# A change to a kernel

A Trainium2 kernel in raw Bass for eight cores. Each change is traced through the code before it is run; then its result is given, and at the end why.

## The inputs

The reference program's inputs, by name, type and shape, before any split over the cores:

~~~text
L0_attn_x: float32 [4, 1024, 128]
L0_attn_Wq: float32 [128, 128]
L0_attn_Wk: float32 [128, 128]
L0_attn_Wv: float32 [128, 128]
L0_attn_Wo: float32 [128, 128]
L0_attn_bo: float32 [128]
L0_attn_rel_emb: float32 [17]
L0_ffn_W_in: float32 [128, 128]
L0_ffn_b_in: float32 [128]
L0_ffn_W_gate: float32 [128, 8]
L0_ffn_b_gate: float32 [8]
L0_ffn_W1: float32 [8, 128, 512]
L0_ffn_b1: float32 [8, 512]
L0_ffn_W2: float32 [8, 512, 128]
L0_ffn_b2: float32 [8, 128]
L0_ffn_W_out: float32 [128, 128]
L0_ffn_b_out: float32 [128]
~~~

## The kernel

This version passes the check below. Parts that the changes do not touch are left out, as marked.

~~~python
from contextlib import ExitStack
import concourse.bass as bass
from concourse import mybir
F32 = mybir.dt.float32
BF16 = mybir.dt.bfloat16
I32 = mybir.dt.int32
ALU = mybir.AluOpType
ACT = mybir.ActivationFunctionType
AXX = mybir.AxisListType.X
P = 128
CORES = 8
BATCH = 4
SEQ = 1024
TILES = SEQ // P
QS = TILES // 2
CHUNK = 512
TPC = CHUNK // P
EXPERTS = 8
HID = 512
HT = HID // P
# ... lines 21 to 36 left out
def columns(*widths):
    at, out = 0, {}
    for name, n in widths:
        out[name] = slice(at, at + n)
# ... lines 41 to 44 left out
P1, P1_ALL = columns(("w_in", P), ("w_gate", EXPERTS), ("b_in", 1), ("b_gate", EXPERTS), ("b1", EXPERTS * HT),
# ... lines 46 to 66 left out
def build(nc, x, k1, p1, p2, w1, w2, out):
    ctx = ExitStack()
    with ctx:
        def sb(name, shape, dt=F32):
            return ctx.enter_context(nc.sbuf_tensor(name, shape, dt))
        def sem(name):
            return ctx.enter_context(nc.semaphore(name))
        PS = ctx.enter_context(nc.psum_tensor("PS", [P, 8, CHUNK], F32))
        bank = [PS[:, i, :] for i in range(8)]
        X = sb("X", [P, TILES, P])
# ... lines 77 to 86 left out
        w2_hi, w2_lo = (weights[:, k, :].rearrange("p (e t d) -> p e t d", e=EXPERTS, t=HT) for k in (2, 3))
        stage_km = sb("stage_km", [P, 2 * W_PART])
        stage = stage_km[:].rearrange("p (w n) -> p w n", w=2)
        w2_turned = stage[:, 1, :].rearrange("p (e t h) -> p e t h", e=EXPERTS, t=HT)
# ... lines 91 to 98 left out
        shared = sb("shared", [P, (EXPERTS + HT) * CHUNK])
        shared_at = [0]
        def part_of_shared(*shape):
# ... lines 102 to 104 left out
            first = shared_at[0]
            shared_at[0] += n
            return shared[:, first:first + n].rearrange(f"p ({' '.join(names)}) -> p {' '.join(names)}",
                                                        **dict(zip(names, shape)))
        mid32 = part_of_shared(HT, CHUNK)
        mid_hi, mid_lo = sb("mid_hi", [P, 2, HT, CHUNK], BF16), sb("mid_lo", [P, 2, HT, CHUNK], BF16)
# ... lines 111 to 124 left out
        Kfull = [sb("Kfull", [P, GROUPS, CHUNK], BF16), mid_hi[:, 0, :, :]]
        RING = 4
        shared_at[0] = 0
        T = part_of_shared(RING, 4, BAND)
        cs, turned = part_of_shared(2, CHUNK), part_of_shared(CHUNK)
        mxp = sb("mxp", [P, RING, 4, 3])
        M4 = sb("M4", [P, RING, P], BF16)
        nmax, nmr = sb("nmax", [P, RING, 4]), sb("nmr", [P, RING, 4])
        PT = sb("PT", [P, RING, 4, P])
        rec = sb("rec", [P, 4 * QS])
        ctxn = xnT[:, 1, :]
        s_x = [sem(f"x_loaded{c}") for c in range(2)]
        s_k1, s_p1, s_p2 = sem("constants_loaded"), sem("first_parameters_loaded"), sem("parameters_loaded")
        s_st1 = [sem(f"w1_staged{k}") for k in range(PIECES)]
        s_st2 = [sem(f"w2_staged{k}") for k in range(PIECES)]
        s_hi, s_lo = sem("w1_hi_ready"), sem("w1_lo_ready")
        s_fold, s_hi2, s_lo2 = sem("w2_folded"), sem("w2_hi_ready"), sem("w2_lo_ready")
        s_vc = sem("vector_chain")
        s_bf = sem("bf16_constants_ready")
        s_b2full, s_b2sum, s_b2hi, s_b2 = (sem("b2_" + n) for n in ("folded", "summed", "hi_ready", "ready"))
# ... lines 145 to 150 stand in the diff
                "lg_ready", "rt_d", "rt_e", "route_ready", "rT_full", "rT_ready", "b2_full", "b2_added",
                "up_full", "mid32_ready", "hi_act", "hi_dve", "lo_dve", "lo_pool", "dn_full", "added")}
        F = {1: ffn_semaphores(1), 2: ffn_semaphores(2)}
        a = {s_: sem("attn_" + s_) for s_ in (
            "xn_ready", "tr_full", "hi_ready", "lo_ready", "x_biased", "pr_full", "pr_hi", "pr_done", "k_ready",
            "k_first", "k_second", "v_full", "v_ready", "nmax_ready", "m_chain", "m4_ready", "nm_ready", "mt_full", "mt_done", "td_ready", "s_full",
            "exp_done", "pv_done", "cs_ready", "ctxn_ready",
            "o_full", "x_added")}
        b_full = [sem(f"attn_b_full{u}") for u in range(2)]
        b_free = [sem(f"attn_b_free{u}") for u in range(2)]
        block = ctx.enter_context(nc.Block())
        chain = [0]
        def gap(dve, ins):
            chain[0] += 1
            count = chain[0]
            ins.then_inc(s_vc, 1)
            yield
            dve.wait_ge(s_vc, count)
        def advance(steps, n):
            for _ in range(n):
                next(steps, None)
# ... lines 172 to 175 left out
        def wait_bank(pe, b):
            if reader[b] is not None:
                pe.wait_ge(*reader[b])
        def dve_layer_norm(dve, t0, tiles, xn_ready):
            ts = slice(t0, t0 + tiles)
            for t in range(t0, t0 + tiles):
                ins = dve.bn_stats(bn[:, t, :], X[:, t, :])
            yield from gap(dve, ins)
            for t in range(t0, t0 + tiles):
                ins = dve.bn_aggr(mv[:, t, :], bn[:, t, :])
            yield from gap(dve, ins)
            yield from gap(dve, dve.tensor_scalar(var_eps[:, ts], mv[:, ts, 1], LN_EPS, None, ALU.add))
            yield from gap(dve, dve.tensor_scalar(rstd[:].bitcast(I32)[:, ts], var_eps[:].bitcast(I32)[:, ts], -0.5, ROOT_GUESS,
                                        ALU.mult, ALU.add))
            for _ in range(NEWTON_STEPS):
                yield from gap(dve, dve.scalar_tensor_tensor(out=newton[:, ts], in0=rstd[:, ts], scalar=-0.5, in1=rstd[:, ts],
                                                   op0=ALU.mult, op1=ALU.mult))
                yield from gap(dve, dve.tensor_tensor(newton[:, ts], newton[:, ts], var_eps[:, ts], ALU.mult))
                yield from gap(dve, dve.scalar_tensor_tensor(out=rstd[:, ts], in0=newton[:, ts], scalar=1.5, in1=rstd[:, ts],
                                                   op0=ALU.add, op1=ALU.mult))
            for t in range(t0, t0 + tiles):
                dve.tensor_scalar(xn[:, t, :], X[:, t, :], mv[:, t, 0:1], rstd[:, t:t + 1],
                                  ALU.subtract, ALU.mult).then_inc(xn_ready, 1)
                yield
        def pe_transpose_tiles(pe, b, t0, tiles, xn_ready, seen, tr_full):
            wait_bank(pe, b)
            for k in range(tiles):
                pe.wait_ge(xn_ready, seen + k + 1)
                ins = pe.matmul(bank[b][:, P * k:P * (k + 1)], xn[:, t0 + k, :], ident, start=(k == 0), stop=True,
                                is_transpose=True, skip_group_check=True)
            ins.then_inc(tr_full, 1)
        PIECE = EPP * HID
        NEXT_PIECE = (0, 1, 4)
        def piece(k):
            return slice(k * PIECE, (k + 1) * PIECE)
# ... lines 211 to 213 left out
        def pool_w1_lo(pool, k):
            pool.wait_ge(s_hi, k + 1)
            for half in range(2):
                cols = slice(k * PIECE + half * PIECE // 2, k * PIECE + (half + 1) * PIECE // 2)
                ins = pool.tensor_tensor(weights[:, 1, cols], stage[:, 0, cols], weights[:, 0, cols], ALU.subtract)
# ... lines 219 to 221 left out
        def pe_fold(pe, e):
# ... lines 223 to 226 left out
            for ht in range(HT):
                ins = pe.matmul(bank[b][:, P * ht:P * (ht + 1)], w2_turned[:, e, ht, :], w_out, start=(ht == 0),
                                stop=True, skip_group_check=True)
            ins.then_inc(s_fold, 1)
            reader[b] = (s_lo2, e + 1)
        def act_fold(act, e):
            act.wait_ge(s_fold, e + 1)
            act.activation(w2_hi[:, e, :, :].rearrange("p t d -> p (t d)"), bank[fold_bank(e)], ACT.Identity,
                           scale=0.5).then_inc(s_hi2, 1)
        def dve_fold(dve, e):
            dve.wait_ge(s_hi2, e + 1)
            dve.scalar_tensor_tensor(out=w2_lo[:, e, :, :].rearrange("p t d -> p (t d)"), in0=bank[fold_bank(e)],
                                     scalar=0.5, in1=w2_hi[:, e, :, :].rearrange("p t d -> p (t d)"),
# ... lines 240 to 247 left out
            act.activation(b2_hi[:], b2o[:], ACT.Identity, scale=0.5).then_inc(s_b2hi, 1)
        def dve_fold_bias(dve):
            dve.wait_ge(s_b2full, 1)
            dve.tensor_tensor(b2o[:], bank[B2_BANK][0:PAIR, 0:P], b_out[0:PAIR, :], ALU.add).then_inc(s_b2sum, 1)
        def dve_fold_bias_lo(dve):
            dve.wait_ge(s_b2hi, 1)
            dve.scalar_tensor_tensor(out=b2_lo[:], in0=b2o[:], scalar=0.5, in1=b2_hi[:],
                                     op0=ALU.mult, op1=ALU.subtract).then_inc(s_b2, 1)
        CHUNKS = {1: ((0, TPC), (TPC, TPC)), 2: ((0, QS // 2), (QS // 2, QS // 2))}
        def tiles_of(n, c):
            t0, tiles = CHUNKS[n][c]
            return slice(t0, t0 + tiles)
        def tokens_of(n, c):
            t0, tiles = CHUNKS[n][c]
            return slice(P * t0, P * (t0 + tiles))
        def width_of(n, c):
# ... lines 264 to 271 stand in the diff
        def units_of(n, c, q, first, last):
            start = width_of(n, c) * (q % UNIT_BUFFERS[n])
            return mid32[:, first:last, start:start + width_of(n, c)]
        def wait_part(engine, n, kind, q, k):
            column = {"hi": 2, "lo": 3}[kind]
            who = PARTS[n][k][column]
            mine = [i for i, part in enumerate(PARTS[n]) if part[column] == who]
            engine.wait_ge(F[n][f"{kind}_{who}"], q * len(mine) + mine.index(k) + 1)
        def pe_ffn_transposes(pe, n, c):
            t0, tiles = CHUNKS[n][c]
            b = INPUT_BANKS[n, c][0]
            pe_transpose_tiles(pe, b, t0, tiles, F[n]["xn_ready"], normed(n, c) - tiles, F[n]["tr_full"])
            reader[b] = (F[n]["xnT_ready"], c + 1)
        def pe_ffn_hidden(pe, n, c):
            pe.wait_ge(F[n]["xnT_ready"], c + 1)
            b = INPUT_BANKS[n, c][1]
            wait_bank(pe, b)
            pe.matmul(bank[b][:, 0:width_of(n, c)], w_in, xnT[:, c, 0:width_of(n, c)], start=True,
                      stop=True).then_inc(F[n]["h_full"], 1)
            reader[b] = (F[n]["h32_ready"], c + 1)
        def pe_ffn_gate(pe, n, c):
            b = INPUT_BANKS[n, c][2]
            pe.wait_ge(F[n]["h32_ready"], c + 1)
            wait_bank(pe, b)
            for k in range(CHUNKS[n][c][1]):
                ins = pe.matmul(bank[b][:, EXPERTS * k:EXPERTS * (k + 1)], h32[:, c, P * k:P * (k + 1)],
                                w_gate, start=(k == 0), stop=True, skip_group_check=True)
            ins.then_inc(F[n]["lg_full"], 1)
            reader[b] = (F[n]["lg_ready"], c + 1)
        def ffn_pe(pe, n):
            f, CH = F[n], len(CHUNKS[n])
            def route_rows(c):
                t0, tiles = CHUNKS[n][c]
# ... lines 305 to 308 left out
                for k in range(tiles):
                    ins = pe.matmul(bank[7][0:PAIR, P * k:P * (k + 1)], route_pair[:, t0 + k, :], ident_bf[:],
                                    start=(k == 0), stop=True, skip_group_check=True)
                ins.then_inc(f["rT_full"], 1)
                reader[7] = (f["rT_ready"], c + 1)
            def bias_sum(c):
# ... lines 315 to 318 left out
                for k in range(CHUNKS[n][c][1]):
                    o, r = bank[6][:, P * k:P * (k + 1)], routeT[:, P * k:P * (k + 1)]
                    pe.matmul(o, r, b2_hi[:], start=(k == 0), stop=False, skip_group_check=True)
                    ins = pe.matmul(o, r, b2_lo[:], start=False, stop=True, skip_group_check=True)
                ins.then_inc(f["b2_full"], 1)
                reader[6] = (f["b2_added"], c + 1)
            def up(c, e):
                cols, width = tokens_of(n, c), width_of(n, c)
                if n == 1 and c == 0 and e % EPP == 0:
                    pe.wait_ge(s_lo, e // EPP + 1)
                if e == 0:
                    pe.wait_ge(f["hi_ready"], c + 1)
                    pe.wait_ge(f["lo_ready"], c + 1)
                for ht in range(HT):
                    i = (c * EXPERTS + e) * HT + ht
                    if i >= HT:
                        pe.wait_ge(f["hi_act" if n == 1 else "mid32_ready"], i + 1 - HT)
                    w_h, w_l = w1_hi[:, e, P * ht:P * (ht + 1)], w1_lo[:, e, P * ht:P * (ht + 1)]
                    pe.matmul(bank[ht][:, 0:width], w_h, t_hi[:, cols], start=True, stop=False)
                    pe.matmul(bank[ht][:, 0:width], w_h, t_lo[:, cols], start=False, stop=False)
# ... lines 339 to 359 stand in the diff
                pe.wait_ge(s_k1, 16)
                pe.wait_ge(s_p1, 16)
                pe_ffn_transposes(pe, n, 0)
                pe_ffn_hidden(pe, n, 0)
                pe_fold(pe, 0)
                pe_ffn_gate(pe, n, 0)
                pe_fold(pe, 1)
                pe_fold_bias(pe)
            for c in range(CH):
                for e in range(EXPERTS):
                    up(c, e)
                    if e == ROUTE_AT[n, c]:
                        route_rows(c)
                    if c and n == 1:
                        if e >= 5:
                            attn_pe_project(pe, 2 * (e - 5))
                    if e:
                        down(c, e - 1)
                    elif c:
                        down(0, EXPERTS - 1)
                    if n == 1 and c == 0 and e < EXPERTS - 2:
                        pe_fold(pe, e + 2)
                    if (n, c, e) == (1, 1, 3):
                        attn_pe_input(pe, 0)
                    if (n, c, e) == (2, 0, 1):
# ... lines 385 to 392 stand in the diff
            if n == 1:
                for i in BEHIND:
                    attn_pe_project(pe, i)
        def act_ffn_transposed(act, n, c):
            act.wait_ge(F[n]["tr_full"], c + 1)
            act.activation(xnT[:, c, 0:width_of(n, c)], bank[INPUT_BANKS[n, c][0]][:, 0:width_of(n, c)],
                           ACT.Identity).then_inc(F[n]["xnT_ready"], 1)
        def act_ffn_hidden_hi(act, n, c):
            act.wait_ge(F[n]["h32_ready"], c + 1)
            act.activation(t_hi[:, tokens_of(n, c)], h32[:, c, 0:width_of(n, c)],
                           ACT.Identity).then_inc(F[n]["hi_ready"], 1)
        def act_route_exp(act, n, c):
            ts = tiles_of(n, c)
            act.wait_ge(F[n]["rt_d"], c + 1)
            act.activation(rt2[:, ts], rt1[:, ts], ACT.Exp).then_inc(F[n]["rt_e"], 1)
        def ffn_act(act, n):
            f, CH = F[n], len(CHUNKS[n])
# ... lines 410 to 414 left out
                act.wait_ge(s_k1, 16)
                act.activation(ident_bf[:], ident, ACT.Identity)
                act.activation(neg_bf[:], neg, ACT.Identity).then_inc(s_bf, 1)
                act.wait_ge(s_p1, 16)
                act_ffn_transposed(act, n, 0)
                act_w1_hi(act, 0)
                act_ffn_hidden_hi(act, n, 0)
                act_fold(act, 0)
            for c in range(CH):
                for e in range(EXPERTS):
                    s, q = e % 2, c * EXPERTS + e
                    if n == 1 and c == 0 and e in NEXT_PIECE:
                        act_w1_hi(act, NEXT_PIECE.index(e) + 1)
                    if n == 1 and c == 0 and e < EXPERTS - 1:
                        act_fold(act, e + 1)
                    if e == ROUTE_AT[n, c] + 1:
# ... lines 431 to 437 stand in the diff
                            act_attention_weights(act, e)
                    if q >= 2:
                        act.wait_ge(f["dn_full"], q - 1)
                    width = width_of(n, c)
                    for k, (first, last, hi_by, _) in enumerate(PARTS[n]):
                        if q >= UNIT_BUFFERS[n]:
                            wait_part(act, n, "lo", q - UNIT_BUFFERS[n], k)
                        for ht in range(first, last):
                            act.wait_ge(f["up_full"], q * HT + ht + 1)
                            act.activation(units_of(n, c, q, ht, ht + 1)[:, 0, :], bank[ht][:, 0:width], ACT.Relu,
                                           bias=b1[:, HT * e + ht:HT * e + ht + 1]).then_inc(f["mid32_ready"], 1)
                            if n == 1:
                                act.activation(mid_hi[:, s, ht, 0:width], bank[ht][:, 0:width], ACT.Relu,
                                               bias=b1[:, HT * e + ht:HT * e + ht + 1]).then_inc(f["hi_act"], 1)
                        if n == 2 and hi_by == "act":
                            act.wait_ge(f["mid32_ready"], q * HT + last)
                            act.activation(mid_hi[:, s, first:last, 0:width], units_of(n, c, q, first, last),
# ... lines 455 to 465 stand in the diff
                            attn_act_input(act, 0)
                        if e >= 5:
                            attn_act_project(act, 2 * (e - 5))
                            attn_act_project(act, 2 * (e - 5) + 1)
            if n == 1:
                for i in BEHIND:
                    attn_act_project(act, i)
        def dve_ffn_hidden(dve, n, c):
            dve.wait_ge(F[n]["h_full"], c + 1)
            dve.tensor_scalar(h32[:, c, 0:width_of(n, c)], bank[INPUT_BANKS[n, c][1]][:, 0:width_of(n, c)], b_in, None,
                              ALU.add).then_inc(F[n]["h32_ready"], 1)
        def dve_ffn_hidden_lo(dve, n, c):
            cols = tokens_of(n, c)
            dve.wait_ge(F[n]["hi_ready"], c + 1)
            dve.tensor_tensor(t_lo[:, cols], h32[:, c, 0:width_of(n, c)], t_hi[:, cols],
                              ALU.subtract).then_inc(F[n]["lo_ready"], 1)
        def dve_ffn_gate(dve, n, c):
            tiles = CHUNKS[n][c][1]
            dve.wait_ge(F[n]["lg_full"], c + 1)
            dve.tensor_tensor(logits[:, tiles_of(n, c), :],
                              bank[INPUT_BANKS[n, c][2]][:, 0:tiles * EXPERTS].rearrange("p (t e) -> p t e", t=tiles),
                              b_gate.unsqueeze(1).to_broadcast([P, tiles, EXPERTS]),
                              ALU.add).then_inc(F[n]["lg_ready"], 1)
            dve.wait_ge(F[n]["lg_ready"], c + 1)
# ... lines 490 to 495 left out
        STEPS_TO_EXP = 12
        def route_weights(dve, n, c):
            ts = tiles_of(n, c)
            bc = [P, CHUNKS[n][c][1], EXPERTS]
            ordb = order.unsqueeze(1).to_broadcast(bc)
            lg, o1, o2, rm, rte = (v[:, ts, :] for v in (logits, oh1, oh2, rtmp, route))
            t1, t2, r1, r2 = (v[:, ts] for v in (top1, top2, rt1, rt2))
            yield from largest(dve, bc, ordb, lg, o1, t1, r1)
            yield from gap(dve, dve.scalar_tensor_tensor(out=rm, in0=o1, scalar=LOWEST, in1=lg,
                                                         op0=ALU.mult, op1=ALU.add))
            yield from largest(dve, bc, ordb, rm, o2, t2, r1)
            dve.tensor_tensor(r1, t2, t1, ALU.subtract).then_inc(F[n]["rt_d"], 1)
            yield
            dve.wait_ge(F[n]["rt_e"], c + 1)
            yield from gap(dve, dve.tensor_scalar(t1, r2, 1.0, None, ALU.add))
# ... lines 511 to 513 left out
            yield from gap(dve, dve.tensor_tensor(o2, o2, r2.unsqueeze(2).to_broadcast(bc), ALU.mult))
            yield from gap(dve, dve.tensor_tensor(rte, o1, o2, ALU.add))
            if n == 1 and c == 0:
                dve.wait_ge(s_zero, 1)
            yield from gap(dve, dve.tensor_copy(route_pair[:, ts, 0:EXPERTS], rte))
            dve.tensor_tensor(route_pair[:, ts, LOW_ROWS:PAIR], rte, route_pair[:, ts, 0:EXPERTS],
                              ALU.subtract).then_inc(F[n]["route_ready"], 1)
        def ffn_dve(dve, n):
            f, CH = F[n], len(CHUNKS[n])
            def parts(c, e, between, n_between):
                s, q = e % 2, c * EXPERTS + e
                if q >= 2:
                    dve.wait_ge(f["dn_full"], q - 1)
                width = width_of(n, c)
                for k, (first, last, hi_by, lo_by) in enumerate(PARTS[n]):
                    hi, lo = mid_hi[:, s, first:last, 0:width], mid_lo[:, s, first:last, 0:width]
                    units = units_of(n, c, q, first, last)
# ... lines 531 to 550 stand in the diff
                Xc = X[:, t0:t0 + tiles, :]
                dve.wait_ge(f["b2_full"], c + 1)
                dve.wait_ge(f["added"], c * EXPERTS + e)
                dve.tensor_tensor(Xc, bank[6][:, 0:P * tiles].rearrange("p (t d) -> p t d", t=tiles), Xc,
                                  ALU.add).then_inc(f["b2_added"], 1)
                dve.wait_ge(f["b2_added"], c + 1)
            if n == 1:
                dve.wait_ge(s_x[0], 16)
                finish(dve_layer_norm(dve, *CHUNKS[n][0], f["xn_ready"]))
                dve_ffn_hidden(dve, n, 0)
                dve_ffn_hidden_lo(dve, n, 0)
                dve_ffn_gate(dve, n, 0)
                dve_fold(dve, 0)
            points = sum(part[2:4].count("dve") for part in PARTS[n])
            small = route_weights(dve, n, 0) if n == 1 else iter(())
# ... lines 566 to 572 stand in the diff
                            dve_fold_bias(dve)
                            advance(small, STEPS_TO_EXP - 3)
                        if (c, e) == (0, 2):
                            dve.wait_ge(s_x[1], 16)
                            small = dve_layer_norm(dve, *CHUNKS[n][1], f["xn_ready"])
                        if (c, e) == (0, 6):
                            dve_ffn_hidden(dve, 1, 1)
                        if (c, e) == (0, 4):
                            small = table
                        if (c, e) == (0, 7):
                            dve_ffn_hidden_lo(dve, 1, 1)
                            dve_ffn_gate(dve, 1, 1)
                            small = route_weights(dve, 1, 1)
                        if (c, e) == (1, 1):
                            dve.wait_ge(f["added"], EXPERTS)
                            small = dve_layer_norm(dve, 0, TPC, a["xn_ready"])
                        if (c, e) == (1, 4):
                            small = table
                        if small is table:
                            pace = 1
                        elif (c, e) in ((1, 1), (1, 2)):
                            pace = 2
                    else:
# ... lines 596 to 608 stand in the diff
                        dve_fold(dve, e + 1)
# ... lines 610 to 623 stand in the diff
                        if e >= 5:
                            attn_dve_project(dve, 2 * (e - 5))
# ... lines 626 to 632 stand in the diff
                        add(0, EXPERTS - 1)
                    if (n, c) == (1, 1) and e >= 5:
                        attn_dve_project(dve, 2 * (e - 5) + 1)
            add(CH - 1, EXPERTS - 1)
            if n == 1:
                for i in BEHIND:
                    attn_dve_project(dve, i)
        def ffn_pool(pool, n):
            f, CH = F[n], len(CHUNKS[n])
            if n == 1:
                for k in range(PIECES):
                    pool_w1_lo(pool, k)
                for step in range(4):
                    pool_attention_weights(pool, step)
                for part in range(2):
                    attn_pool_keys(pool, KEYS[0], 2 * part, 2 * part + 2)
                return
            for c in range(CH):
                for e in range(EXPERTS):
                    s, q = e % 2, c * EXPERTS + e
                    first, last, width = *PARTS[n][0][0:2], width_of(n, c)
                    wait_part(pool, n, "hi", q, 0)
                    if q >= 2:
                        pool.wait_ge(f["dn_full"], q - 1)
                    pool.tensor_tensor(mid_lo[:, s, first:last, 0:width], units_of(n, c, q, first, last),
                                       mid_hi[:, s, first:last, 0:width], ALU.subtract).then_inc(f["lo_pool"], 1)
        def dve_band(dve):
# ... lines 660 to 663 left out
            for dist in range(CLIP):
                yield from gap(dve, dve.scalar_tensor_tensor(out=A[:, EDGE:], in0=shift[:, 144 + dist:144 + dist + P + CLIP],
                                                             scalar=rel_diff[:, dist:dist + 1], in1=A[:, EDGE:],
                                                             op0=ALU.mult, op1=ALU.add))
            yield from gap(dve, dve.tensor_scalar(A[:], A[:], rel[:, CLIP:CLIP + 1], None, ALU.add))
            dve.tensor_scalar(msk[:], neg, 0.0, None, ALU.is_lt)
            yield from gap(dve, dve.tensor_scalar(m2[:], A[:, P:], -1.0, 1.0, ALU.mult, ALU.add))
            yield from gap(dve, dve.tensor_tensor(m2[:], m2[:], msk[:], ALU.mult))
            yield from gap(dve, dve.tensor_tensor(A[:, P:], A[:, P:], m2[:], ALU.add))
            dve.tensor_copy(A0[:, P:], A[:, P:])
            yield from gap(dve, dve.tensor_scalar(keep[:], c1[:, K1["pad"]], -1.0, 1.0, ALU.mult, ALU.add))
            yield from gap(dve, dve.tensor_scalar(A0[:, 0:P], A[:, 0:P], keep[:], c1[:, K1["pad"]],
                                                  ALU.mult, ALU.add))
# ... lines 677 to 680 left out
        def act_attention_weights(act, step):
# ... lines 682 to 687 left out
            elif step == 1:
# ... lines 689 to 709 left out
        KEYS = [i for i, (what, _) in enumerate(PROJ) if what in (KEY_EVEN, KEY_ODD)]
# ... lines 711 to 722 left out
        def attn_dve_input(dve, chunk):
            cols = slice(CHUNK * chunk, CHUNK * (chunk + 1))
            dve.wait_ge(a["hi_ready"], chunk + 1)
            dve.tensor_tensor(t_lo[:, cols], bank[ATTN_INPUT_BANK[chunk]], t_hi[:, cols],
                              ALU.subtract).then_inc(a["lo_ready"], 1)
        def attn_pe_project(pe, i):
            what, g = PROJ[i]
            chunk = 1 if what == KEY_EVEN else 0
            cols = slice(CHUNK * chunk, CHUNK * (chunk + 1))
# ... lines 732 to 737 left out
            pe.matmul(bank[b], wa_hi[:, w, g, :], t_hi[:, cols], start=True, stop=False)
            pe.matmul(bank[b], wa_lo[:, w, g, :], t_hi[:, cols], start=False, stop=False)
            if i in (0, EVEN):
                pe.wait_ge(a["lo_ready"], chunk + 1)
            pe.matmul(bank[b], wa_hi[:, w, g, :], t_lo[:, cols], start=False, stop=True).then_inc(a["pr_full"], 1)
# ... lines 743 to 752 left out
        def attn_dve_project(dve, i):
# ... lines 754 to 756 left out
            if what in (FAR, NEAR):
                dst = QF[:, g, :] if what == FAR else QB[:, g, :]
                dve.scalar_tensor_tensor(out=dst, in0=hi, scalar=c1[:, K1["qlo"]], in1=src,
                                         op0=ALU.mult, op1=ALU.add).then_inc(a["pr_done"], 1)
                return
            lo = 0
            if what == KEY_EVEN:
                lo = P
                dve.scalar_tensor_tensor(out=keys_full(i)[:, 0:P], in0=hi[:, 0:P], scalar=c1[:, K1["klo0"]],
                                         in1=src[:, 0:P], op0=ALU.mult, op1=ALU.add)
            dve.scalar_tensor_tensor(out=keys_full(i)[:, lo:], in0=hi[:, lo:], scalar=c1[:, K1["klo"]],
                                     in1=src[:, lo:], op0=ALU.mult, op1=ALU.add).then_inc(a["pr_done"], 1)
# ... lines 769 to 771 left out
        def attn_pool_keys(pool, i, first=0, last=4):
# ... lines 773 to 776 left out
            for j in range(first, last):
# ... lines 778 to 780 left out
            if last == 4:
# ... lines 782 to 800 left out
        def attn_pe_values(pe, r):
            wait_bank(pe, value_bank(r))
            for k in range(TPC):
                tok = slice(P * (TPC * r + k), P * (TPC * r + k + 1))
                o = bank[value_bank(r)][:, P * k:P * (k + 1)]
                pe.matmul(o, t_hi[:, tok], wv_hi[:], start=(k == 0), stop=False, skip_group_check=True)
                pe.matmul(o, t_hi[:, tok], wv_lo[:], start=False, stop=False, skip_group_check=True)
                ins = pe.matmul(o, t_lo[:, tok], wv_hi[:], start=False, stop=True, skip_group_check=True)
# ... lines 809 to 828 left out
        HALVES = [(t, n, u) for t, (g, s) in enumerate(STAGES) for n in range(len(far_steps(s))) for u in range(2)]
        UNITS = [(t, kt) for t, (g, s) in enumerate(STAGES) for kt in range(2 * s + 2)]
        def lowered_by(t):
            return sum(s > 0 for _, s in STAGES[:t + 1])
        last_unit = [max(i for i, (t, _) in enumerate(UNITS) if t == st) for st in range(len(STAGES))]
# ... lines 834 to 838 left out
        def attention_events():
# ... lines 840 to 847 left out
            def values_before(last):
                nonlocal values_done
                while values_done < last:
                    values(values_done)
                    values_done += 1
            def values(i):
                ev.append(("PV", i))
                t = UNITS[i][0]
                if i == last_unit[t] and t % QS == QS - 1:
                    w = t // QS
                    ev.append(("CS", w))
                    if w != LAST_BLOCK:
                        small.extend((k + 2 * m + 1, step, w) for m, step in enumerate(("N", "O")))
# ... lines 861 to 870 left out
            while k <= len(HALVES) or ready or lowered is not None or lower is not None or small or late or norm or route:
# ... lines 872 to 876 left out
                if lowered is not None:
                    ready.extend(i for i, (st, _) in enumerate(UNITS) if st == lowered)
# ... lines 879 to 905 left out
                if norm:
                    norm -= 1
                    ev.append(("LN", norm))
                    if not norm:
                        small.extend((k + 2 * m + 1, step, 0) for m, step in enumerate(("FT", "FH", "FG")))
# ... lines 911 to 921 left out
        def pe_event(pe, kind, i):
            if kind == "B":
# ... lines 924 to 936 left out
                qs = slice(P * s, P * (s + 1))
                for j in (2 * u, 2 * u + 1):
                    if band:
                        pe.matmul(bank[j][:, far + P:far + BAND], ident_bf[:], neg_bf[:],
                                  start=True, stop=False, skip_group_check=True)
                    if far:
                        ins = pe.matmul(bank[j][:, 0:far], QF[:, g, qs], KM[:, g, j, k0:k1_],
                                        start=not band, stop=True, skip_group_check=True)
                    if band:
                        ins = pe.matmul(bank[j][:, far:far + BAND], QB[:, g, qs], KM[:, g, j, k1_:k1_ + BAND],
                                        start=False, stop=True, skip_group_check=True)
                ins.then_inc(b_full[u], 1)
            elif kind == "MP":
# ... lines 950 to 955 left out
                pe.matmul(bank[7][:, 0:P], ident_bf[:], QF[:, g, P * s:P * (s + 1)], start=True, stop=False,
                          skip_group_check=True)
                pe.matmul(bank[7][:, 0:P], M4[:, i % RING, :], ident_bf[:], start=False, stop=True,
                          skip_group_check=True).then_inc(a["mt_full"], 1)
                reader[7] = (a["mt_done"], n)
            elif kind == "S":
# ... lines 962 to 969 left out
                for j in range(4):
                    o = slice(P * j, P * (j + 1))
                    if kt >= 2 * s:
                        ins = pe.matmul(bk[:, o], T[:, t % RING, j, P * (kt - 2 * s):P * (kt - 2 * s + 1)], ident,
                                        start=(j == 0), stop=True, is_transpose=True, skip_group_check=True)
                    else:
                        ins = pe.matmul(bk[:, o], KM[:, g, j, P * kt:P * (kt + 1)], QF[:, g, P * s:P * (s + 1)],
                                        start=(j == 0), stop=True, skip_group_check=True)
                ins.then_inc(a["s_full"], 1)
                reader[4 + i % 2] = (a["exp_done"], i + 1)
            elif kind == "PV":
# ... lines 981 to 988 left out
                o = slice(P * (t % QS), P * (t % QS + 1))
                for j in range(4):
                    ins = pe.matmul(bank[6][32 * j:32 * (j + 1), o], vaug[:, (1 - kt % 2) * QS + kt // 2, 4 * g + j, :],
                                    PT[:, i % RING, j, :], start=(kt == 0), stop=(kt == 2 * s + 1),
                                    skip_group_check=True)
                ins.then_inc(a["pv_done"], 1)
                reader[6] = (a["cs_ready"], t // QS + 1)
            elif kind == "O":
# ... lines 997 to 999 left out
                for k, g, s in block_steps(i):
                    o = slice(P * (s % 2), P * (s % 2 + 1))
                    ins = pe.matmul(bank[b][:, o], ctxn[:, P * k:P * (k + 1)], wo[:, g, :], start=(k == 0),
                                    stop=(k >= QS // 2), skip_group_check=True)
                ins.then_inc(a["o_full"], 1)
                reader[b] = (a["x_added"], i + 1)
            elif kind == "FT":
                pe_ffn_transposes(pe, 2, 0)
            elif kind == "FH":
                pe_ffn_hidden(pe, 2, 0)
            elif kind == "FG":
                pe_ffn_gate(pe, 2, 0)
        def act_event(act, kind, i):
# ... lines 1013 to 1018 left out
            elif kind == "MA":
# ... lines 1020 to 1024 left out
            elif kind == "CS":
# ... lines 1026 to 1029 left out
            elif kind == "FTA":
                act_ffn_transposed(act, 2, 0)
            elif kind == "FHD":
                act_ffn_hidden_hi(act, 2, 0)
            elif kind == "RT" and i == ROUTE_ROUNDS // 2:
                act_route_exp(act, 2, 0)
        def pool_event(pool, kind, i):
            if kind == "M":
# ... lines 1038 to 1043 left out
                if STAGES[i][1]:
# ... lines 1045 to 1049 left out
                    pool.tensor_tensor(nmr[:, r, :], m4v[:, :, 24], m4v[:, :, 25], ALU.add).then_inc(a["nm_ready"], 1)
                    pool.wait_ge(a["nm_ready"], n)
                pool.tensor_tensor(T[:, r, :, :], T[:, r, :, :],
                                   lowest[:, r, :].unsqueeze(2).to_broadcast([P, 4, BAND]),
                                   ALU.add).then_inc(a["td_ready"], 1)
                if i < 4:
                    attn_pool_keys(pool, KEYS[-1], i, i + 1)
                if i == 4:
                    pool.wait_ge(a["xn_ready"], TPC)
                    pool.tensor_tensor(X[:, 0:QS, :], X[:, 0:QS, :], bo.unsqueeze(1).to_broadcast([P, QS, P]),
                                       ALU.add).then_inc(a["x_biased"], 1)
        first_route = route_weights(nc.vector, 2, 0)
        first_norm = dve_layer_norm(nc.vector, *CHUNKS[2][0], F[2]["xn_ready"])
# ... lines 1063 to 1072 left out
        def dve_event(dve, kind, i):
            if kind == "R":
# ... lines 1075 to 1077 left out
                js = slice(2 * u, 2 * u + 2)
# ... lines 1079 to 1096 left out
            elif kind == "M":
# ... lines 1098 to 1107 left out
            elif kind == "ND":
                finish(normalise(dve, i))
            elif kind == "OD":
# ... lines 1111 to 1116 left out
                Xq = X[:, slots[0]:slots[-1] + 1, :]
                dve.tensor_tensor(Xq, bank[block_bank(i)][:, 0:P * len(slots)].rearrange("p (t d) -> p t d", d=P), Xq,
                                  ALU.add).then_inc(a["x_added"], 1)
            elif kind == "LN":
                if i == NORM_ROUNDS - 1:
                    dve.wait_ge(a["x_added"], LAST_BLOCK // 2 + 1)
                if i:
                    advance(first_norm, NORM_PACE)
                else:
                    finish(first_norm)
            elif kind == "FHD":
                dve_ffn_hidden(dve, 2, 0)
            elif kind == "RT":
                if i:
                    advance(first_route, STEPS_TO_EXP // 2)
                else:
                    finish(first_route)
            elif kind == "FGD":
                dve_ffn_hidden_lo(dve, 2, 0)
# ... lines 1136 to 1157 left out
        def attention_dve(dve):
            dve.wait_ge(F[1]["added"], 2 * EXPERTS)
# ... lines 1160 to 1171 left out
                attn_pool_keys(pool, i)
            for kind, i in EVENTS:
                pool_event(pool, kind, i)
        @block.sync
        def _(sp):
            def load_x(c):
                sp.dma_start(X[:, TPC * c:TPC * (c + 1), :],
                             x[TPC * c:TPC * (c + 1)].rearrange("t p d -> p t d")).then_inc(s_x[c], 16)
            def load_experts(k):
                sp.dma_start(stage[:, 0, piece(k)], w1[:, piece(k)]).then_inc(s_st1[k], 16)
                sp.dma_start(stage[:, 1, piece(k)], w2[:, piece(k)]).then_inc(s_st2[k], 16)
            load_x(0)
            sp.dma_start(c1[:], k1).then_inc(s_k1, 16)
            sp.dma_start(par1[:], p1).then_inc(s_p1, 16)
            load_experts(0)
            load_x(1)
            load_experts(1)
# ... lines 1189 to 1199 stand in the diff
            pool.memset(M4[:], 0.0)
            pool.memset(vaug[:], 0.0).then_inc(s_zero, 1)
            pool.wait_ge(s_zero, 1)
            pool.memset(vaug[:, :, :, HD:HD + 1], 1.0).then_inc(s_one, 1)
            ffn_pool(pool, 1)
            attention_pool(pool)
            ffn_pool(pool, 2)
        @block.vector
        def _(dve):
            ffn_dve(dve, 1)
            attention_dve(dve)
            ffn_dve(dve, 2)
        @block.scalar
        def _(act):
            ffn_act(act, 1)
            attention_act(act)
# ... lines 1216 to 1221 left out
def kernel(**inputs):
# ... lines 1223 to 1236 left out
    p1 = np.concatenate([given("ffn_W_in"), given("ffn_W_gate"), given("ffn_b_in").reshape(P, 1),
                         rows(given("ffn_b_gate")), given("ffn_b1").reshape(EXPERTS * HT, P).T,
# ... lines 1239 to 1250 left out
    for core in range(CORES):
        b, odd = divmod(core, 2)
        tiles = [max(t - 1 + odd, 0) for t in stored]
        per_core.append({"x": np.ascontiguousarray(x[b][tiles]), "k1": consts(not odd), **shared})
# ... lines 1255 to 1261 left out
    for core in range(CORES):
# ... lines 1263 to 1265 left out
~~~

## The check

Each version is built for the chip and then run in the instruction-level simulator with its race detector on. The run must end, and the outputs must be finite and agree with the reference within bounds. A version can fail by a data race, a semaphore race, a deadlock, NaN or inf, wrong values, a read of memory that it has not written, or a refusal by the build. The simulator fills memory that was never written with NaN and refuses most reads of bytes that still belong to an earlier tile.

## Change 1, to the kernel above

~~~diff
--- before.py
+++ after.py
@@ -145,6 +145,7 @@
         s_zero, s_one = sem("zeros_ready"), sem("ones_ready")
         s_scale, s_scaled, s_ahi, s_aw = (sem("attention_" + n) for n in ("scale", "scaled", "hi", "weights_ready"))
         s_out = sem("stored")
+        s_first_tile, s_first_added = sem("last_first_tile_full"), sem("last_first_tile_added")
         def ffn_semaphores(n):
             return {s: sem(f"ffn{n}_{s}") for s in (
                 "xn_ready", "tr_full", "xnT_ready", "h_full", "hi_ready", "h32_ready", "lo_ready", "lg_full",
@@ -264,8 +265,9 @@
             return P * CHUNKS[n][c][1]
         def normed(n, c):
             return sum(tiles for _, tiles in CHUNKS[n][:c + 1])
-        ROUTE_AT = {(1, 0): 6, (1, 1): 1, (2, 0): 1, (2, 1): 2}
-        INPUT_BANKS = {(1, 0): (6, 7, 6), (1, 1): (4, 5, 6), (2, 0): (7, 7, 7), (2, 1): (4, 7, 6)}
+        ROUTE_AT = {(1, 0): 6, (1, 1): 1, (2, 0): 1, (2, 1): 3}
+        INPUT_BANKS = {(1, 0): (6, 7, 6), (1, 1): (4, 5, 6), (2, 0): (7, 7, 7), (2, 1): (5, 7, 6)}
+        INPUT_AT = {1: 4, 2: 5}
         PARTS = {1: ((0, 1, "act", "dve"), (1, 2, "act", "dve"), (2, 3, "act", "dve"), (3, 4, "act", "dve")),
                  2: ((0, 2, "act", "pool"), (2, 4, "dve", "dve"))}
         UNIT_BUFFERS = {1: 1, 2: 2}
@@ -339,21 +341,25 @@
                     pe.matmul(bank[ht][:, 0:width], w_l, t_hi[:, cols], start=False, stop=True).then_inc(f["up_full"], 1)
             def down(c, e):
                 s, q = e % 2, c * EXPERTS + e
+                last_of_all = (n, c, e) == (2, 1, EXPERTS - 1)
                 if n == 1 and c == 0:
                     pe.wait_ge(s_lo2, e + 1)
                 wait_bank(pe, 4 + s)
                 for k, (first, last, _, _) in enumerate(PARTS[n]):
                     wait_part(pe, n, "hi", q, k)
                     wait_part(pe, n, "lo", q, k)
-                    for ht in range(first, last):
-                        for t in range(CHUNKS[n][c][1]):
-                            o, cols = bank[4 + s][:, P * t:P * (t + 1)], slice(P * t, P * (t + 1))
-                            m_h, m_l = mid_hi[:, s, ht, cols], mid_lo[:, s, ht, cols]
-                            pe.matmul(o, m_h, w2_hi[:, e, ht, :], start=(ht == 0 and t == 0), stop=False,
-                                      skip_group_check=True)
-                            pe.matmul(o, m_h, w2_lo[:, e, ht, :], start=False, stop=False, skip_group_check=True)
-                            ins = pe.matmul(o, m_l, w2_hi[:, e, ht, :], start=False, stop=(ht == HT - 1),
-                                            skip_group_check=True)
+                    hts, ts = range(first, last), range(CHUNKS[n][c][1])
+                    by_tile = last_of_all and last == HT
+                    for ht, t in [(ht, t) for t in ts for ht in hts] if by_tile else [(ht, t) for ht in hts for t in ts]:
+                        o, cols = bank[4 + s][:, P * t:P * (t + 1)], slice(P * t, P * (t + 1))
+                        m_h, m_l = mid_hi[:, s, ht, cols], mid_lo[:, s, ht, cols]
+                        pe.matmul(o, m_h, w2_hi[:, e, ht, :], start=(ht == 0 and t == 0), stop=False,
+                                  skip_group_check=True)
+                        pe.matmul(o, m_h, w2_lo[:, e, ht, :], start=False, stop=False, skip_group_check=True)
+                        ins = pe.matmul(o, m_l, w2_hi[:, e, ht, :], start=False, stop=(ht == HT - 1),
+                                        skip_group_check=True)
+                        if by_tile and (t, ht) == (0, HT - 1):
+                            ins.then_inc(s_first_tile, 1)
                 ins.then_inc(f["dn_full"], 1)
                 reader[4 + s] = (f["added"], q + 1)
             if n == 1:
@@ -385,8 +391,8 @@
                         pe_event(pe, "O", LAST_BLOCK)
                     if e == ROUTE_AT[n, c] + 1:
                         bias_sum(c)
-                    if c == 0 and 4 <= e <= 6:
-                        (pe_ffn_transposes, pe_ffn_hidden, pe_ffn_gate)[e - 4](pe, n, 1)
+                    if c == 0 and 0 <= e - INPUT_AT[n] <= 2:
+                        (pe_ffn_transposes, pe_ffn_hidden, pe_ffn_gate)[e - INPUT_AT[n]](pe, n, 1)
                     if c and n == 1 and e >= 5:
                         attn_pe_project(pe, 2 * (e - 5) + 1)
             down(CH - 1, EXPERTS - 1)
@@ -431,7 +437,7 @@
                         route_copy(c)
                     if n == 1 and c == 0 and e == 5:
                         act_ffn_transposed(act, 1, 1)
-                    if (n, c, e) in ((1, 0, 7), (2, 0, 6)):
+                    if (n, c, e) in ((1, 0, 7), (2, 0, 7)):
                         act_ffn_hidden_hi(act, n, 1)
                     if n == 1 and c == 1:
                         if e < 3:
@@ -455,11 +461,11 @@
                                            ACT.Identity).then_inc(f["hi_act"], 1)
                     if (n, c, e) == (1, 0, 0):
                         act_fold_bias(act)
-                    if (n, c, e) == (2, 0, 4):
+                    if (n, c, e) == (2, 0, 5):
                         act_ffn_transposed(act, 2, 1)
                     if (n, c, e) == (1, 0, 0):
                         act_route_exp(act, 1, 0)
-                    if (n, c, e) in ((1, 0, EXPERTS - 1), (2, 1, 0)):
+                    if (n, c, e) in ((1, 0, EXPERTS - 1), (2, 1, 1)):
                         act_route_exp(act, n, 1)
                     if n == 1 and c:
                         if e == 4:
@@ -531,20 +537,26 @@
                     if hi_by == "dve":
                         dve.wait_ge(f["mid32_ready"], q * HT + last)
                         dve.tensor_copy(hi, units).then_inc(f["hi_dve"], 1)
-                        advance(between, n_between)
                     if lo_by == "dve":
                         wait_part(dve, n, "hi", q, k)
                         dve.tensor_tensor(lo, units, hi, ALU.subtract).then_inc(f["lo_dve"], 1)
                         advance(between, n_between)
             def add(c, e):
                 q, (t0, tiles) = c * EXPERTS + e, CHUNKS[n][c]
-                dve.wait_ge(f["dn_full"], q + 1)
+                last_of_all = (n, c, e) == (2, 1, EXPERTS - 1)
+                if last_of_all:
+                    dve.wait_ge(s_first_tile, 1)
+                else:
+                    dve.wait_ge(f["dn_full"], q + 1)
                 if q:
                     dve.wait_ge(f["added"], q)
                 for k in range(tiles):
                     ins = dve.scalar_tensor_tensor(out=X[:, t0 + k, :], in0=bank[4 + e % 2][:, P * k:P * (k + 1)],
                                                    scalar=route[:, t0 + k, e:e + 1], in1=X[:, t0 + k, :],
                                                    op0=ALU.mult, op1=ALU.add)
+                    if last_of_all and k == 0:
+                        ins.then_inc(s_first_added, 1)
+                        dve.wait_ge(f["dn_full"], q + 1)
                 ins.then_inc(f["added"], 1)
             def add_bias(c, e):
                 t0, tiles = CHUNKS[n][c]
@@ -566,7 +578,7 @@
             table = dve_band(dve)
             for c in range(CH):
                 for e in range(EXPERTS):
-                    pace = 3 * n
+                    pace = 3
                     if n == 1:
                         if (c, e) == (0, 0):
                             pace = 1
@@ -596,13 +608,14 @@
                         if (c, e) == (0, 2):
                             dve.wait_ge(a["x_added"], LAST_BLOCK + 1)
                             small = dve_layer_norm(dve, *CHUNKS[2][1], F[2]["xn_ready"])
-                        if c == 0 and e in (2, 3):
-                            pace = 5
+                        pace = 6
                         if (c, e) == (0, 7):
+                            dve_ffn_hidden_lo(dve, 2, 1)
+                        if (c, e) == (1, 0):
                             dve_ffn_gate(dve, 2, 1)
                             small = route_weights(dve, 2, 1)
-                        if (c, e) in ((0, 7), (1, 0)):
-                            pace = 4
+                        if (c, e) == (1, 1):
+                            pace = STEPS_TO_EXP - 6
                         if (c, e) == (0, 0):
                             dve_event(dve, "ND", LAST_BLOCK)
                     if n == 1 and c == 0 and e < EXPERTS - 1:
@@ -610,14 +623,12 @@
                     parts(c, e, small, pace)
                     if (n, c, e) == (1, 0, 0):
                         dve_fold_bias_lo(dve)
-                    if (n, c, e) in ((1, 0, 1), (1, 0, 3), (1, 1, 0), (1, 1, 2), (1, 1, 7), (2, 0, 3), (2, 1, 1)):
+                    if (n, c, e) in ((1, 0, 1), (1, 0, 3), (1, 1, 0), (1, 1, 2), (1, 1, 7), (2, 0, 4), (2, 1, 2)):
                         finish(small)
                     if (n, c, e) == (2, 0, 1):
                         dve_event(dve, "OD", LAST_BLOCK)
-                    if (n, c, e) == (2, 0, 5):
+                    if (n, c, e) == (2, 0, 6):
                         dve_ffn_hidden(dve, 2, 1)
-                    if (n, c, e) == (2, 0, 6):
-                        dve_ffn_hidden_lo(dve, n, 1)
                     if (n, c) == (1, 1):
                         if e == 4:
                             attn_dve_input(dve, 0)
@@ -626,7 +637,11 @@
                     if e:
                         if (n, c, e) == (2, 1, 1):
                             add(0, EXPERTS - 1)
-                        add(c, e - 1)
+                        elif (n, c, e) == (2, 1, 2):
+                            add(1, 0)
+                            add(1, 1)
+                        else:
+                            add(c, e - 1)
                         if e == ROUTE_AT[n, c] + 1:
                             add_bias(c, e)
                     elif c and n == 1:
@@ -1189,11 +1204,15 @@
             sp.dma_start(par2[:], p2).then_inc(s_p2, 16)
             load_experts(2)
             load_experts(3)
-            for c, (t0, tiles) in enumerate(CHUNKS[2]):
-                sp.wait_ge(F[2]["added"], EXPERTS * (c + 1))
-                sp.dma_start(out[t0:t0 + tiles].rearrange("t p d -> p t d"),
-                             X[:, t0:t0 + tiles, :]).then_inc(s_out, 16)
-            sp.wait_ge(s_out, 16 * len(CHUNKS[2]))
+            first, last = CHUNKS[2]
+            sp.wait_ge(F[2]["added"], EXPERTS)
+            sp.dma_start(out[first[0]:first[0] + first[1]].rearrange("t p d -> p t d"),
+                         X[:, first[0]:first[0] + first[1], :]).then_inc(s_out, 16)
+            sp.wait_ge(s_first_added, 1)
+            sp.dma_start(out[last[0]], X[:, last[0], :]).then_inc(s_out, 16)
+            sp.wait_ge(F[2]["added"], 2 * EXPERTS)
+            sp.dma_start(out[last[0] + 1], X[:, last[0] + 1, :]).then_inc(s_out, 16)
+            sp.wait_ge(s_out, 16 * 3)
         @block.gpsimd
         def _(pool):
             pool.memset(route_pair[:], 0.0)
~~~

### Trace

1. The hunks in order.
- Two semaphores are added: `s_first_tile`, `s_first_added`.
- `ROUTE_AT[2,1]` goes 2→3, the transposes of `INPUT_BANKS[2,1]` move from bank 4 to bank 5, and `INPUT_AT` is added.
- `down`: for (2,1,7), the part with `last == HT` runs tile by tile and increments `s_first_tile` after tile 0.
- PE: input transposes, hidden and gate of layer 2 chunk 1 move to e = 5, 6, 7.
- ACT: `hidden_hi` moves to (2,0,7), transposed copy to (2,0,5), exp to (2,1,1).
- DVE `parts`: the `advance` after the hi copy is removed.
- DVE `add`: the last one waits `s_first_tile`, does k=0, increments `s_first_added`, then waits `dn_full`.
- DVE loop: paces, gate at (1,0), finishes at (2,0,4) and (2,1,2), hidden at (2,0,6), hidden_lo at (2,0,7), adds (1,0) and (1,1) moved to (1,2).
- SP: three stores, with `s_out` reaching 48.

2. Does the move to bank 5 keep its readers? At PE (0,5) the order is `up(0,5)`, `down(0,4)` in bank 4, then transposes in bank 5. `reader[5]` is then `(added, 4)` from `down(0,3)`. DVE issues `add(0,3)` in iteration (0,4). The transposes set `reader[5] = (xnT_ready, 2)`, and `down(0,5)` at PE (0,6) waits for it. ACT performs the copy after its parts of (0,5). The bank has an ordered reader on both sides.

3. Are `xn` and the transposes in step? The norm starts at (0,2), advances 6 at (0,2), (0,3) and (0,4), and `finish` follows at (0,4). PE waits `xn_ready` for 2+1 and 2+2 at (0,5). No DVE instruction before that finish needs those transposes, so no cycle arises.

4. Do hidden and gate follow? PE (0,6) waits `xnT_ready` 2 and writes bank 7. DVE hidden after `parts(0,6)` waits `h_full` 2 and gives `h32_ready` 2. ACT (0,7) begins with `hidden_hi`, and DVE (0,7) begins with `hidden_lo` on `hi_ready` 2. PE gate at (0,7) waits `h32_ready` 2 and writes bank 6, whose reader is `(b2_added, 1)`, given by `add_bias` at (0,2). DVE gate at (1,0) waits `lg_full` 2. `up(1,0)` waits `hi_ready` and `lo_ready` at 2. All producers come earlier.

5. Can the exp starve? `advance` now runs once per layer-2 expert, because only the second part has `lo_by == "dve"`. From (1,0): 6 steps, then `STEPS_TO_EXP - 6` = 6 at (1,1), giving 12. The body of `largest` is left out. The layer-1 start uses the same constant: `advance(small, 9)` plus paced steps of 1 in (0,0), then `act_route_exp`, and the attention route uses two halves of 6. With 12 steps, `rt_d` reaches 2 during DVE (1,1); ACT waits for it after its own (1,1) parts, which DVE needs first. DVE step 13, in `parts(1,2)`, waits `rt_e` 2, already next on ACT. It closes for the printed constant.

6. Do the delayed adds block PE? At DVE (1,1) only `add(0,7)` is issued, giving `added` 8. `down(1,1)` in bank 5 waits `(added, 8)`, which is met. `down(1,0)` in bank 4 waits `(added, 7)`, met at (0,7). `parts(1,2)` has q = 10 and waits `dn_full` 9, from `down(1,0)` at PE (1,1). Then `finish(small)`, `add(1,0)` with `dn_full` 9 and `add(1,1)` with `dn_full` 10. `down(1,2)` at PE (1,3) needs `added` 9, which then exists. The route columns of tiles 2 and 3 are complete before these adds.

7. Route rows and bias: PE (1,3) runs `route_rows(1)` after the finish at DVE (1,2). ACT copies at (1,4), PE `bias_sum` is at (1,4), and DVE `add_bias(1,4)` waits `added` 8+4 = 12, reached by `add(1,3)` just before. The counts agree.

8. Removed `advance` after `tensor_copy(hi, units)`: no data wait goes with it. `wait_part(dve, n, "hi", q, k)` still stands before the subtract, so the read of `hi` remains ordered by `hi_dve`.

9. The last `down(1,7)`: s = 1, q = 15, bank 5, two tiles. The part (0,2) runs in the old order. The part (2,4) runs (ht,t) = (2,0), (3,0), (2,1), (3,1), three matmuls each. The third matmul of (3,0) carries `s_first_tile`; the third of (3,1) carries `dn_full` 16. Start flags are unaffected, since `ht == 0` lies in the first part. The Trainium skill's tensor engine page says matmuls start and complete in program order, so at `s_first_tile` = 1 the columns 0:128 hold their final sums.

10. What does PE do between the two increments? It still issues six matmuls with output `bank[5][:, 128:256]` on all 128 partitions. DVE, released by `dve.wait_ge(s_first_tile, 1)` with `added` 15 already given by `add(1,6)` ahead of it, runs `in0=bank[4 + e % 2][:, 0:128]`, that is bank 5, columns 0:128, all partitions. `dve.wait_ge(f["dn_full"], q + 1)` stands after this read, so it does not cover it.

11. Is that harmless because the columns differ? The two accesses share no byte: 512 bytes at offset 0 against 512 bytes at offset 512 of one 2 KiB bank. The Trainium skill's PSUM page states that a TensorE write and a VectorE read of one bank and quadrant at once collide even at disjoint columns, with error status and mostly wrong read data. It asks for semaphores by bank. Nothing orders the six matmuls against the read in either direction: PE waits on nothing after `s_first_tile`, and DVE does not wait for `dn_full`. At roughly 56 ns per warm 128-column matmul, the write span is about 340 ns, long enough to overlap the read.

12. Could another semaphore close it? `reader[5]` was tested by `wait_bank` before the whole down. The part waits for `hi` and `lo` also precede the first matmul of part 2. Neither lies between tile 0 and tile 1. The conflict stays open.

13. Stores: the tile 2 DMA waits `s_first_added`, attached to the writing instruction, and DVE writes tile 2 no more. Tile 3 waits `added` 16. `out[2]` and `X[:, 2, :]` are both [128,128]. Three stores give 48, and only the full total is waited for, so no partial count is misread.

14. Weighing: the rescheduled input, route and add chain appears ordered and free of a cycle. The early read of bank 5 during the tile 1 matmuls is unordered at the bank level on every core. The forecast is a PSUM bank conflict between PE and DVE in the last down projection. What remains for a pass is a check that compares bytes only, in which case the values would be right.

Verdict before the run: it fails with a data race (chance of passing: 11 in 100).

### Result

The version failed with a data race.

~~~text
PsumBankConflict: PSUM bank conflict (core 0): DVE READ(PS) and the earlier PE WRITE(PS) both use PSUM bank 5, partitions 0-31, and nothing orders them: the earlier instruction is PE instruction #2585 and engine DVE is only synchronized with PE instructions through #2579.
Prior Instruction I-5664 :  PE Matmult out=[dt.float32@PS_set+2688:[[4096, 128], [1, 128]]] in=[dt.bfloat16@weights_set+12160:[[16384, 128], [1, 128]], dt.bfloat16@mid_lo_set+3712:[[4096, 128], [1, 128]]] start_tensor_calc=False stop_tensor_calc=True tile_size=(128, 128) tile_position=(0, 0)  update:S[ffn2_dn_full]++1
Current Instruction I-1464 : DVE TensorScalarPtr wait:S[ffn2_added]>=15 out=[dt.float32@X_set+256:[[1024, 128], [1, 128]]] in=[dt.float32@PS_set+2560:[[4096, 128], [1, 128]], dt.float32@route_set+23:[[64, 128], [1, 1]], dt.float32@X_set+256:[[1024, 128], [1, 128]]] op0=AluOpType.mult reverse0=False op1=AluOpType.add reverse1=False apply_transpose=False is_tensor_scalar_addr=False is_scalar_tensor_tensor=True is_tensor_tensor_scan=False negate_second_output=False  update:S[last_first_tile_added]++1
~~~

## Trying a fix

Steps 10 and 11 found this. PE #2585, the matmul carrying `ffn2_dn_full` at PS+2688, is the last of six tile 1 writes in bank 5; DVE, synchronized through #2579, reads PS+2560 for `last_first_tile_added`. Tile 1 needs its own bank; bank 7 is idle after `rT_ready`.

~~~diff
--- before.py
+++ after.py
@@ -346,4 +346,6 @@
                     pe.wait_ge(s_lo2, e + 1)
                 wait_bank(pe, 4 + s)
+                if last_of_all:
+                    wait_bank(pe, 7)
                 for k, (first, last, _, _) in enumerate(PARTS[n]):
                     wait_part(pe, n, "hi", q, k)
@@ -352,7 +354,8 @@
                     by_tile = last_of_all and last == HT
                     for ht, t in [(ht, t) for t in ts for ht in hts] if by_tile else [(ht, t) for ht in hts for t in ts]:
-                        o, cols = bank[4 + s][:, P * t:P * (t + 1)], slice(P * t, P * (t + 1))
+                        b = 7 if last_of_all and t else 4 + s
+                        o, cols = bank[b][:, P * t:P * (t + 1)], slice(P * t, P * (t + 1))
                         m_h, m_l = mid_hi[:, s, ht, cols], mid_lo[:, s, ht, cols]
-                        pe.matmul(o, m_h, w2_hi[:, e, ht, :], start=(ht == 0 and t == 0), stop=False,
+                        pe.matmul(o, m_h, w2_hi[:, e, ht, :], start=(ht == 0 and (t == 0 or last_of_all)), stop=False,
                                   skip_group_check=True)
                         pe.matmul(o, m_h, w2_lo[:, e, ht, :], start=False, stop=False, skip_group_check=True)
@@ -552,5 +555,6 @@
                     dve.wait_ge(f["added"], q)
                 for k in range(tiles):
-                    ins = dve.scalar_tensor_tensor(out=X[:, t0 + k, :], in0=bank[4 + e % 2][:, P * k:P * (k + 1)],
+                    b = 7 if last_of_all and k else 4 + e % 2
+                    ins = dve.scalar_tensor_tensor(out=X[:, t0 + k, :], in0=bank[b][:, P * k:P * (k + 1)],
                                                    scalar=route[:, t0 + k, e:e + 1], in1=X[:, t0 + k, :],
                                                    op0=ALU.mult, op1=ALU.add)
~~~

All bank 5 writes now precede `s_first_tile`, and the tile 1 read of bank 7 waits for `dn_full` 16. `reader[7]` is `(rT_ready, 2)`, set by `route_rows(1)`, and ACT gives it at (1,4), so no cycle arises. Bank 7 gets its own start at `ht == 0`; no count changes. The remaining risk is a fault in the stores, which the message may have hidden; they appear ordered. Chance of passing: 90 in 100.

The patched version passed the check.

The run confirms that, with tile 1 in bank 7, the check finds no conflict and the values agree; the patched version was not run on a chip. The patch cures the fault: tile 0's sums share no bank with PE's later writes. It keeps the early add and the three stores, and gives up only bank 7 during the last down projection. `wait_bank(pe, 7)` and the extra start were not tested apart.

## Why change 1 failed

The deciding rule, stated by the message and the Trainium skill's PSUM page alike, is that two engines on one bank and quadrant need an order even where no byte is shared. Before the change, `add` waited for `dn_full` before either read, which put every PE write of that bank first.

By the same page a chip would be harmed if the accesses overlap: an error status and mostly wrong read data. Not run.

The trace in hindsight. The forecast was right, and by the real cause. Steps 10 and 11 decided it, and step 12 closed the other waits. Their bank 5, columns, `added` 15 and six matmuls all recount.

Step 1 is false in "adds (1,0) and (1,1) moved to (1,2)": only `add(1, 0)` moved, since `add(c, e - 1)` already issued `add(1, 1)` at (1,2).

Step 5 rested on the unprinted `largest` and `ROUTE_ROUNDS`, and step 7 partly on unprinted waits in `route_rows`. The patched version keeps the rescheduled chain and the three stores and passes, which settles those doubts for the simulator. The first result also rules out step 14's bytes-only check.

To carry over. When a change lets DVE read the first part of a matmul result before the rest is done, list the PE writes still to come that nothing orders after the read, and check that none uses the same PSUM bank and quadrant, even at disjoint columns.
